# A change to a kernel

A Trainium2 kernel in raw Bass. Each change is traced through the code before it is run; then its result is given, and at the end why.

## The inputs

From the reference program:

~~~python
kernel_name = 'mk_conv_preact_d4_conv_nchw8_r4_adc212'
~~~

The reference program's inputs, by name, type and shape:

~~~text
x: float32 [2, 8, 256, 256]
L0_conv_w1: float32 [8, 256, 1024]
L0_conv_b1: float32 [8, 1024]
L0_conv_w2: float32 [8, 1024, 256]
L0_conv_b2: float32 [8, 256]
L1_conv_weight: float32 [8, 8, 3, 3]
L1_conv_bias: float32 [8]
L2_conv_w1: float32 [8, 256, 1024]
L2_conv_b1: float32 [8, 1024]
L2_conv_w2: float32 [8, 1024, 256]
L2_conv_b2: float32 [8, 256]
L3_conv_w1: float32 [8, 256, 1024]
L3_conv_b1: float32 [8, 1024]
L3_conv_w2: float32 [8, 1024, 256]
L3_conv_b2: float32 [8, 256]
~~~

## The kernel

This version passes the check below. Parts that the changes do not touch are left out, as marked.

~~~python
from contextlib import ExitStack
import concourse.bass as bass
import concourse.mybir as mybir
F32 = mybir.dt.float32
F32R = mybir.dt.float32r
ALU = mybir.AluOpType
ACT = mybir.ActivationFunctionType
AX = mybir.AxisListType
B, C, N, D, H = 2, 8, 256, 256, 1024
PART = 128
DC = D // PART
NC = N // PART
TOK = B * N
HT = H // PART
NPAIR = C // 2
LAYERS = 3
EXPERTS = LAYERS * C
BCOLS = C * HT + C * DC
GN_EPS = 1e-5
RING = 4
GROUPS = 2
SPAN = PART // GROUPS
SQUARE = 32
NSQ = PART // SQUARE
KS = 3
ROWS = PART // C
OUTR = ROWS - (KS - 1)
NBLK = -(-D // OUTR)
DP = OUTR * (NBLK - 1) + ROWS
NP = N + 2
TILES = -(-NBLK // 2)
CRING, HRING = 4, 3
BEHIND = 4
BANKS = 3
BOTH = tuple(range(B))
HALVED = (C - 1, C)
PASSES = [(E, bs) for E in range(EXPERTS) for bs in (((0,), (1,)) if E in HALVED else (BOTH,))]
UNITS = HT * len(PASSES)
FINAL = len(PASSES) - 1
def pass_of(E, b):
    return next(p for p, (e, bs) in enumerate(PASSES) if e == E and b in bs)
def first_pass(E):
    return pass_of(E, 0)
def last_pass(E):
    return pass_of(E, B - 1)
def unit(p, t):
    return HT * p + t
def halved(p):
    return len(PASSES[p][1]) == 1
def width(p):
    return N * len(PASSES[p][1])
SPLITS = [(p, b) for p, (E, bs) in enumerate(PASSES) for b in bs]
def split_no(p, b):
    return SPLITS.index((p, b))
def evicted_by(p):
    return DC * (p + 1)
PA, PB, PC, PD = (pass_of(E, b) for E in HALVED for b in range(B))
def split_steps():
    at = {}
    for p, b in SPLITS[2:]:
        if p == PD:
            at[unit(PC, 6)] = (p, b)
        elif p != PC:
            at[unit(p - 1, (4 if p == 2 else 2) + 2 * b)] = (p, b)
    return at
AHEAD = 2
def chunk(E, k):
    return (0, 1, 4, 2, 3, 5, 6, 7)[k] if E == 0 else k
def split_by(E, k):
    return 8 * E + [chunk(E, i) for i in range(8)].index(k) + 1
def weight_steps():
    at = {0: [(0, 2)], 1: [(0, 3), (0, 4)], 2: [(0, 5), (0, 6)], 3: [(0, 7)]}
    for E in range(1, EXPERTS):
        p = first_pass(E) - 1
        steps = [unit(p, t) for t in range(HT)]
        if E == 1:
            steps = [3, 4, 4, 5, 5, 6, 7, 7]
        elif E == C:
            steps = [unit(q, t) for q in (PA, PB) for t in (1, 3, 5, 7)]
        elif E == C + 1:
            steps = [unit(PC, 7)] + [unit(PD, t) for t in range(1, 8)]
        for k, u in enumerate(steps):
            at.setdefault(u, []).append((E, k))
    return at
SPLIT_AT = split_steps()
WEIGHTS_AT = weight_steps()
TURNS = (9, 11, 13, 15, 25, 27, 29, 31)
READ_BACK = {5: (0,), 6: (1, 2), 7: (3,), 8: (4, 5)}
LAST = dict(evict=0, sums=1, aggregate=1, mean=3, eps=5, scale=6)
FIRST = dict(sums=13, aggregate=13, mean=14, eps=15, scale=16, split=17, round=18)
def usual(p, sums):
    return dict(sums=sums, aggregate=unit(p, 1), mean=unit(p, 3), variance=unit(p, 5), eps=unit(p, 6), scale=unit(p, 7))
JOBS = [
    ((0,), BOTH, -1, {}),
    ((2,), BOTH, -1, dict(aggregate=7, mean=8, variance=10, eps=10, scale=11)),
    ((4,), BOTH, -1, usual(2, {4: unit(2, 0)})),
    ((6,), BOTH, -1, usual(4, {6: unit(4, 0)})),
    ((0, 2, 4), BOTH, 0, usual(PA, {0: unit(3, 0), 2: unit(5, 0), 4: unit(PA, 0)})),
    ((6,), (0,), 0, dict(early=unit(PA, 6), sums={6: unit(PB, 2)}, aggregate=unit(PB, 2), mean=unit(PB, 3),
                         variance=unit(PB, 4), eps=unit(PB, 4), scale=unit(PB, 5))),
    ((6,), (1,), 0, dict(early=unit(PB, 6))),
    ((0,), (0,), 0.5, {}),
    ((0,), (1,), 0.5, dict(sums={0: unit(PC, 2)}, aggregate=unit(PC, 2), mean=unit(PC, 4), variance=unit(PC, 5),
                           eps=unit(PC, 5), scale=unit(PC, 5))),
    ((2,), BOTH, 0.5, usual(PD, {2: unit(PD, 0)})),
    ((4, 6), BOTH, 0.5, usual(pass_of(10, 0), {6: unit(pass_of(9, 0), 4), 4: unit(pass_of(10, 0), 0)})),
    ((0, 2, 4), BOTH, 1, dict(sums={0: unit(pass_of(11, 0), 0), 2: unit(pass_of(13, 0), 0),
                                    4: unit(pass_of(14, 0), 3)},
                              aggregate=unit(pass_of(14, 0), 4), mean=unit(pass_of(14, 0), 5),
                              variance=unit(pass_of(14, 0), 6), eps=unit(pass_of(14, 0), 7),
                              scale=unit(pass_of(15, 0), 0))),
    ((6,), BOTH, 1, usual(pass_of(20, 0), {6: unit(pass_of(20, 0), 0)})),
]
SECOND_SUMS = 3
SECOND_TURN = 3
PAIRS = 3
NJOBS = len(JOBS)
LAST_CONV_JOB = {b: max(J for J, (_, bs, of, _) in enumerate(JOBS) if of == 0 and b in bs) for b in range(B)}
LAST_JOB = LAST_CONV_JOB[B - 1]
FIRST_JOB = LAST_JOB + 1
def jobs_at(stage, u):
    return [J for J, job in enumerate(JOBS) if job[3].get(stage) == u]
def made_by(E):
    return (-1, 0.5, 1)[E // C]
def place(of):
    return (-1, 0, 0.5, 1).index(of)
def job_of(E, b):
    e = E % C
    return next(J for J, job in enumerate(JOBS) if job[2] == made_by(E) and e - e % 2 in job[0] and b in job[1])
def weighed(J):
    return sum(len(job[0]) * len(job[1]) for job in JOBS[:J])
def rows_back(k):
    d, end = OUTR * k, min(OUTR * (k + 1), D)
    j = 1
    parts = []
    while d < end:
        n = min(end, (d // SPAN + 1) * SPAN) - d
        parts.append((j, n, d // PART, d % PART // SPAN, d % SPAN))
        d, j = d + n, j + n
    return parts
PIECES_BACK = sum(len(rows_back(k)) for k in range(NBLK))
def blocks(q):
    b, i = divmod(q, TILES)
    first = 4 * (i // 2) + i % 2
    return b, slice(first, min(first + 3, NBLK), 2)
def blocks_in(q):
    own = blocks(q)[1]
    return range(own.start, own.stop, own.step)
def tile_width(q):
    return len(blocks_in(q))
assert sorted(k for q in range(TILES) for k in blocks_in(q)) == list(range(NBLK))
def build(nc, x, w1, b1, w2, b2, cw, cb, out):
    x1_dram = nc.dram_tensor("x1_scratch", (C, DP, TOK), F32, kind="Internal").ap()
    with ExitStack() as ctx:
        def sb(name, shape, dt=F32, where=ctx):
            return where.enter_context(nc.sbuf_tensor(name, shape, dt))
        def bank(name):
            return ctx.enter_context(nc.psum_tensor(name, [PART, 512], F32))
        def sem(name):
            return ctx.enter_context(nc.semaphore(name))
# ... lines 161 to 163 left out
        XT = sb("XT", [PART, DC, C, B, N])
        W1raw = sb("W1raw", [PART, DC, H])
        W2raw = sb("W2raw", [PART, HT, D])
# ... lines 167 to 170 left out
        XN = sb("XN", [PART, DC, B, N])
        Xh = sb("Xh", [PART, 2, DC, B, N], F32R)
        Xl = sb("Xl", [PART, 2, DC, B, N], F32R)
        ident = sb("ident", [PART, PART])
# ... lines 175 to 177 left out
        bias1_rows = sb("bias1_rows", [C * HT, LAYERS, PART])
# ... lines 179 to 182 left out
        BN = sb("BN", [PART, NPAIR, B, 2, 6])
        MV = sb("MV", [PART, PAIRS, B, 2])
        DM = sb("DM", [PART, PAIRS, B])
        SQ = sb("SQ", [PART, PAIRS, B])
        Q = sb("Q", [PART, PAIRS, B])
        VE = sb("VE", [PART, PAIRS, B])
        NEG = sb("NEG", [PART, LAYERS + 1, NPAIR, 2, B])
        RS = sb("RS", [PART, LAYERS + 1, NPAIR, B])
        CST = sb("CST", [PART, B])
        shift = sb("shift", [PART, NPAIR])
        shifted = sb("shifted", [PART, C, NPAIR])
        CB = sb("CB", [PART, C, B])
# ... lines 195 to 216 left out
        BAND = sb("BAND", [PART, KS, ROWS, C], F32R)
        sb("spare_mid", [PART, 320])
        with ExitStack() as use:
            NAT = sb("NAT", [PART, NPAIR, B, 2, NC, D], F32, use)
        with ExitStack() as use:
            XFIN = sb("XFIN", [PART, 2, DC, B, N], F32, use)
            OUTT = sb("OUTT", [PART, B, NC * D], F32, use)
        XC = sb("XC", [PART, B, NBLK, NP])
        HR = sb("HR", [PART, 2, TOK])
# ... lines 226 to 228 left out
        ACC = [[bank(f"ACC_{i}_{m}") for m in range(DC)] for i in range(2)]
        STAT = bank("STAT")
        TR = bank("TR")
        ROT = [ACC[1][0], ACC[1][1], ACC[0][0], ACC[0][1]]
        x_first = [sem(f"x_first{i}") for i in range(2 * B)]
# ... lines 234 to 237 left out
        w1_in, w2_in, bias_in, conv_in = sem("w1_in"), sem("w2_in"), sem("bias_in"), sem("conv_in")
# ... lines 239 to 241 left out
        bias_moved, bias_tr, bias1_t, bias2_t = sem("bias_moved"), sem("bias_tr"), sem("bias1_t"), sem("bias2_t")
        bn_done, mv_done, mean_mm, dm_done = sem("bn_done"), sem("mv_done"), sem("mean_mm"), sem("dm_done")
# ... lines 244 to 246 left out
        whi, wlo = sem("whi"), sem("wlo")
# ... lines 248 to 259 left out
        x2_in = [sem(f"x2_in{b}") for b in range(B)]
# ... lines 261 to 264 left out
        def wait(eng, s, value):
            if value > 0:
                eng.wait_ge(s, value)
        def of_job(J, t):
            es, bs, _, _ = JOBS[J]
            return t[:, 0:len(es), bs[0]:bs[-1] + 1]
        def stat(J, i):
            return of_job(J, STAT[:, PAIRS * B * i:PAIRS * B * (i + 1)].rearrange("p (k b) -> p k b", b=B))
        def kept(J, t):
            es, bs, of, _ = JOBS[J]
            return t[:, place(of), es[0] // 2:es[0] // 2 + len(es)]
        def acc(p, m):
            return ACC[p % 2][m][:, 0:width(p)]
        def conv_bank(q):
            return (ACC[PC % 2] + [TR])[q % BANKS]
        def w1_loaded(E):
            return 16 * min(E, C - 1) + 16 * GROUPS * max(E + 1 - C, 0)
        def w2_columns(w, E):
            return w.rearrange("p t (c g i) -> p (t c) g i", c=DC, g=GROUPS)
        def w2_stored(w, E):
            if E < C or E == EXPERTS - 1:
                return w2_columns(w, E)
            return w.rearrange("p t (c i g) -> p (t c) g i", c=DC, g=GROUPS)
        def bank_of(i):
            return ROT[i % 4 if i < 6 else i % 2]
        def evacuated(i):
            return (in_evac_dve, i // 2 - 2) if i % 2 == 0 else (in_evac_act, i // 2 + 3)
        def stored(e):
            return 16 * NSQ * e
        def same_slot(p):
            E, bs = PASSES[p]
            return [pass_of(E - 2, b) for b in bs] if E >= 2 else []
        @block.sync
        def _(sp):
            def load_second(e):
                for b in range(B):
                    sp.dma_start(NAT[:, 1, b, e], x[b, 2 + e].rearrange("(c p) d -> p c d", p=PART)
                                 ).then_inc(x_second[e], 16)
            def load_squares(g, e):
                for b in range(B):
                    for k in range(NSQ):
                        own = x[b, 2 * g + e, 0, SQUARE * k:SQUARE * (k + 1)]
                        runs = bass.AP(tensor=own.tensor, offset=own.offset,
                                       ap=[[N // SQUARE * D, SQUARE], [PART, N // SQUARE * DC], [1, SQUARE]])
                        sp.dma_start(NAT[SQUARE * k:SQUARE * (k + 1), g, b, e].rearrange("p c d -> p (c d)")
                                     .rearrange("p (a r) -> p a r", r=SQUARE), runs).then_inc(x_in[g], 16)
            def load_biases():
                for f in range(LAYERS):
                    sp.dma_start(bias1_rows[:, f, :], b1[f].rearrange("e (t p) -> (e t) p", p=PART)).then_inc(bias_in, 16)
                    sp.dma_start(bias2_rows[C * DC * f:C * DC * (f + 1)], b2[f].rearrange("e (c p) -> (e c) p", p=PART)
                                 ).then_inc(bias_in, 16)
            def load_w1(E):
                f, e = divmod(E, C)
                wait(sp, wlo, split_by(E - 1, 3) if E else 0)
                if f == 0:
                    sp.dma_start(W1raw[:], w1[f][e].rearrange("(c p) h -> p c h", p=PART)).then_inc(w1_in, 16)
                    return
                for g in range(GROUPS):
                    sp.dma_start(W1raw[g:PART:GROUPS], w1[f][e].rearrange("(c g i) h -> g i c h", g=GROUPS, i=SPAN)[g]
                                 ).then_inc(w1_in, 16)
            def load_w2(E):
                f, e = divmod(E, C)
                wait(sp, wlo, 8 * E)
                sp.dma_start(W2raw[:], w2[f][e].rearrange("(t p) d -> p t d", p=PART)).then_inc(w2_in, 16)
            for e in range(2):
                sp.dma_start(NAT[:, 0, 0, e], x[0, e].rearrange("(c p) d -> p c d", p=PART)).then_inc(x_first[B * e], 16)
            for hh in range(2):
                sp.dma_start(W1raw[:, :, 512 * hh:512 * hh + 512],
                             w1[0][0][:, 512 * hh:512 * hh + 512].rearrange("(c p) h -> p c h", p=PART)
                             ).then_inc(w1_first[hh], 16)
                if hh == 0:
                    load_biases()
                    for i in range(2 * B):
                        sp.wait_ge(x_first[i], 16)
                    load_second(0)
                sp.dma_start(W2raw[:, HT // 2 * hh:HT // 2 * (hh + 1)],
                             w2[0][0][H // 2 * hh:H // 2 * (hh + 1)].rearrange("(t p) d -> p t d", p=PART)
                             ).then_inc(w2_first[hh], 16)
            load_second(1)
            load_w1(1)
            load_w2(1)
            load_squares(2, 0)
            load_w1(2)
            load_squares(2, 1)
            load_w2(2)
            def load_conv():
                for i in range(C):
                    sp.dma_start(conv_rep[i:PART:C], cw[:, i].rearrange("o a b -> o (a b)").unsqueeze(0)
                                 .broadcast_to([ROWS, C, KS * KS])).then_inc(conv_in, 16)
                sp.dma_start(conv_out[:], cw.rearrange("o i a b -> o (i a b)").unsqueeze(0)
                             .broadcast_to([ROWS, C, C * KS * KS])).then_inc(conv_in, 16)
                sp.dma_start(conv_bias[:], cb.unsqueeze(0).broadcast_to([PART, C])).then_inc(conv_in, 16)
            def store_x1(e, bs, done):
                sp.wait_ge(evicted, evicted_by(pass_of(e, bs[-1])))
                cols = slice(bs[0] * N, (bs[-1] + 1) * N)
                rows = x1_dram[e, :, cols].rearrange("r (b n) -> r b n", n=N)
                for i, b in enumerate(bs):
                    sp.dma_start(rows[1:D + 1, i].rearrange("(c p) n -> p c n", p=PART), XT[:, :, e, b]
                                 ).then_inc(done, 16)
                    sp.dma_start(rows[D + 1:DP, i], XT[PART - 1:PART, DC - 1, e, b].unsqueeze(1)
                                 .broadcast_to([1, DP - D - 1, N])).then_inc(done, 16)
                sp.dma_start(rows[0:1], XT[0:1, 0, e, bs[0]:bs[-1] + 1]).then_inc(done, 16)
            def load_xc(e, bs, stored, value, done):
                if e == 0:
                    sp.wait_ge(in_turned, B * C // 2)
                sp.wait_ge(stored, value)
                for b in bs:
                    first = x1_dram[e, 0:ROWS, b * N:(b + 1) * N]
                    windows = bass.AP(tensor=first.tensor, offset=first.offset,
                                      ap=[[TOK, ROWS], [OUTR * TOK, NBLK], [1, N]])
                    sp.dma_start(XC[e:PART:C, b, :, 1:N + 1], windows).then_inc(done, 16)
            def give_back(q):
                b, own = blocks(q)
                sp.wait_ge(cadded, q + 1)
                for j, n, c, g, i in rows_back(own.start):
                    sp.dma_start(XT[GROUPS * i + g:GROUPS * (i + n):GROUPS, c, :, b],
                                 XC[j * C:(j + n) * C, b, own.start, 1:N + 1]).then_inc(x2_in[b], 16)
            for E in range(3, C + 1):
                store_x1(E - 3, BOTH, x1_out)
# ... lines 384 to 436 left out
        def _(pool):
            nc.gpsimd.memset(ident[:], 0.0).then_inc(diag_zero, 1)
            nc.gpsimd.memset(ones_mean[:], 1.0 / PART).then_inc(consts, 1)
            nc.gpsimd.memset(half[:], -0.5).then_inc(consts, 1)
# ... lines 441 to 453 left out
            def rstd(J):
                es, bs, of, _ = JOBS[J]
                pool.wait_ge(ve_done, J + 1)
                nc.gpsimd.tensor_tensor(kept(J, RS)[:, :, bs[0]:bs[-1] + 1], of_job(J, VE), of_job(J, half), ALU.pow
                                        ).then_inc(rs_done, 1)
            def double_edges(b):
                pool.wait_ge(xc_in, 16 * B * (C - 1))
                pool.wait_ge(xc_last[b], 16)
                nc.gpsimd.tensor_copy(XC[:, b, :, 0:1], XC[:, b, :, 1:2]).then_inc(pads, 1)
                nc.gpsimd.tensor_copy(XC[:, b, :, NP - 1:NP], XC[:, b, :, N:N + 1]).then_inc(pads, 1)
                pool.wait_ge(pads, 2 + 2 * b)
            for J in range(NJOBS):
                rstd(J)
                if J == 0:
                    pool.wait_ge(bias_in, 16 * 2 * LAYERS)
                    nc.gpsimd.tensor_copy(bias2_apart[:].rearrange("r (i g) -> r g i", g=GROUPS),
                                          bias2_rows[:].rearrange("r (g i) -> r g i", g=GROUPS)).then_inc(bias_moved, 1)
# ... lines 471 to 474 left out
        def _(act):
            def x_evac(i):
                e, b = divmod(i, B)
                act.wait_ge(in_tr, i + 1)
                src = bank_of(i)
                nc.scalar.activation(XT[:, :, e, b], src[:].rearrange("p (c n) -> p c n", c=DC), ACT.Copy
                                     ).then_inc(in_evac_act, 1)
            def w_hi(E, k):
                par, free = E % 2, HT * (last_pass(E - 2) + 1) if E >= 2 else 0
                k = chunk(E, k)
                if k < 4:
                    hh, c = divmod(k, DC)
                    if E == 0:
                        act.wait_ge(w1_first[hh], 16)
                    else:
                        act.wait_ge(w1_in, w1_loaded(E))
                    wait(act, g1_done, free)
                    at = slice(hh * 512, hh * 512 + 512)
                    dst, src = W1h[:, par, c, at], W1raw[:, c, at]
                else:
                    if E == 0:
                        act.wait_ge(w2_first[(k - 4) // 2], 16)
                    else:
                        act.wait_ge(w2_in, 16 * E)
                    wait(act, g2_done, free)
                    at = slice(2 * (k - 4), 2 * (k - 4) + 2)
                    dst, src = w2_stored(W2h[:, par, at], E), w2_columns(W2raw[:, at], E)
                nc.scalar.activation(dst, src, ACT.Copy).then_inc(whi, 1)
            def x_hi(p, b):
                E = PASSES[p][0]
                par = E % 2
                act.wait_ge(xn_done, split_no(p, b) + 1)
                if E >= 2:
                    act.wait_ge(g1_done, HT * (pass_of(E - 2, b) + 1))
                nc.scalar.activation(Xh[:, par, :, b], XN[:, :, b], ACT.Copy).then_inc(xhi, 1)
            def gelu(u):
# ... lines 511 to 514 left out
                wait(act, hlo, u - 1)
                act_of_layer = ACT.Gelu if f == LAYERS - 1 else ACT.Gelu_apprx_tanh
                col = HT * e + t
                nc.scalar.activation(HR[:, u % 2, 0:n], G1[u % 2][:, 0:n], act_of_layer,
# ... lines 519 to 523 left out
            def conv_high(q):
                b, own = blocks(q)
                w = tile_width(q)
                if q == 0:
                    act.wait_ge(prep, 5 + KS + KS * (KS + 2))
                if q % TILES == 0:
                    act.wait_ge(pads, 2 + 2 * b)
                    act.wait_ge(cst_done, 2 + 2 * b)
                wait(act, conv_mm, q - HRING + 1)
                nc.scalar.activation(Ch[:, q % HRING, 0:w], XC[:, b, own], ACT.Copy, scale=CST[:, b:b + 1]
                                     ).then_inc(chi, 1)
            def give_back(q):
                b, own = blocks(q)
                if tile_width(q) < 2:
                    return
                act.wait_ge(cadded, q + 1)
                for j, n, c, g, i in rows_back(blocks_in(q)[-1]):
                    nc.scalar.dma_start(XT[GROUPS * i + g:GROUPS * (i + n):GROUPS, c, :, b],
                                        XC[j * C:(j + n) * C, b, blocks_in(q)[-1], 1:N + 1]).then_inc(x2_in[b], 16)
            for e in range(2):
                nc.scalar.dma_start(NAT[:, 0, 1, e], x[1, e].rearrange("(c p) d -> p c d", p=PART)
                                    ).then_inc(x_first[B * e + 1], 16)
            act.wait_ge(consts, 2)
            nc.scalar.activation(gelu_table[:], half[:, 0], ACT.Gelu_apprx_tanh)
            for i in range(4):
                x_evac(i)
            for k in range(2):
                w_hi(0, k)
            x_hi(0, 0)
            act.wait_ge(bias_tr, LAYERS)
            nc.scalar.activation(BT1[:], TR[:, 0:LAYERS * C * HT].rearrange("p (f c) -> p f c", f=LAYERS), ACT.Copy
                                 ).then_inc(bias1_t, 1)
            x_evac(4)
            act.wait_ge(bias1_t, 1)
            for u in range(UNITS):
                p, t = divmod(u, HT)
                E = PASSES[p][0]
                if u == unit(PC, 0):
                    for q in range(B * TILES):
                        conv_high(q)
                        if q >= BEHIND:
                            give_back(q - BEHIND)
                        if q == FIRST["round"]:
                            x_hi(PC, 0)
                    for q in range(B * TILES - BEHIND, B * TILES):
                        give_back(q)
                gelu(u)
                for weight in WEIGHTS_AT.get(u, ()):
                    w_hi(*weight)
                if u in SPLIT_AT:
                    x_hi(*SPLIT_AT[u])
                if u == SECOND_TURN:
                    x_evac(6)
            act.wait_ge(final_done, 1)
            act.wait_ge(out_st[0], stored(C - 1))
            nc.scalar.activation(OUTT[:, 0], ACC[FINAL % 2][0][:], ACT.Copy
                                 ).then_inc(out_evac, 1)
        @block.vector
        def _(dve):
            def x_evac(i):
                e, b = divmod(i, B)
                dve.wait_ge(in_tr, i + 1)
                nc.vector.tensor_copy(XT[:, :, e, b], bank_of(i)[:].rearrange("p (c n) -> p c n", c=DC)
                                      ).then_inc(in_evac_dve, 1)
            def turn_in(g, i):
                e, b = divmod(i, B)
                if i == 0:
                    dve.wait_ge(x_in[g], 16 * 2 * B * NSQ)
                src = NAT[:, g, b, e].rearrange("p c d -> p (c d)").rearrange("p (s c r) -> p c s r", c=DC, r=SQUARE)
                for c in range(DC):
                    ins = nc.vector.transpose(XT[:, c, 2 * g + e, b].rearrange("p (i s) -> p s i", i=SQUARE), src[:, c])
                ins.then_inc(in_turned, 1)
            summed, fixed = [0], [0]
            def sums_of_rows(g, i):
                e, b = divmod(i, B)
                dve.wait_ge(*((x_first[i], 16) if g == 0 else (x_second[e], 16 * B)))
                nc.vector.bn_stats(BN[:, g, b, e], NAT[:, g, b, e].rearrange("p c d -> p (c d)")).then_inc(bn_done, 1)
                summed[0] += 1
            def sums(J, e, channels=(0, 1)):
                _, bs, of, _ = JOBS[J]
                for b in bs:
                    for i in channels:
                        if of == -1:
                            dve.wait_ge(in_turned, 2 * e - 4)
                        if of == 0:
                            dve.wait_ge(evicted, evicted_by(pass_of(e + i, b)))
                        elif of == 0.5:
                            dve.wait_ge(x2_in[b], 16 * PIECES_BACK)
                        elif of == 1:
                            dve.wait_ge(evicted, evicted_by(pass_of(C + e + i, b)))
                        nc.vector.bn_stats(BN[:, e // 2, b, i], XT[:, :, e + i, b]).then_inc(bn_done, 1)
                        summed[0] += 1
                if of == 0.5:
                    dve.wait_ge(bn_done, summed[0])
                    for b in bs:
                        dve.wait_ge(cb_done, b + 1)
                        for i in channels:
                            at = BN[:, e // 2, b, i, 1:5:3]
                            nc.vector.tensor_scalar(at, at, CB[:, e + i, b:b + 1], None, ALU.add).then_inc(mean_fixed, 1)
                            fixed[0] += 1
            def aggregate(J):
                es, bs, of, _ = JOBS[J]
                dve.wait_ge(bn_done, summed[0])
                wait(dve, mean_fixed, fixed[0])
                for k, e in enumerate(es):
                    for b in bs:
                        nc.vector.bn_aggr(MV[:, k, b], BN[:, e // 2, b].rearrange("p i s -> p (i s)")).then_inc(mv_done, 1)
            def deviate(J):
                es, bs, of, _ = JOBS[J]
                mv = of_job(J, MV)
                dve.wait_ge(mean_mm, J + 1)
                nc.vector.tensor_tensor(of_job(J, DM), mv[:, :, :, 0], stat(J, 0), ALU.subtract).then_inc(dm_done, 1)
                neg = kept(J, NEG)[:, :, :, bs[0]:bs[-1] + 1]
                if of != 0.5:
                    nc.vector.tensor_scalar(neg[:, :, 0], stat(J, 0), -1.0, None, ALU.mult).then_inc(neg_done, 1)
                else:
                    bias = CB[:, es[0]:es[-1] + 2, bs[0]:bs[-1] + 1].rearrange("p (k i) b -> p k i b", i=2)
                    nc.vector.tensor_tensor(neg, bias, stat(J, 0).unsqueeze(2).broadcast_to([PART, len(es), 2, len(bs)]),
# ... lines 642 to 646 left out
            def add_eps(J):
                dve.wait_ge(var_mm, J + 1)
                wait(dve, rs_done, J)
                nc.vector.tensor_scalar(of_job(J, VE), stat(J, 1), GN_EPS, None, ALU.add).then_inc(ve_done, 1)
# ... lines 651 to 663 left out
            def norm(p, b):
                E = PASSES[p][0]
                J = job_of(E, b)
                l, g = place(made_by(E)), E % C // 2
                i = E % 2 if made_by(E) == 0.5 else 0
                dve.wait_ge(neg_done, J + 1)
                dve.wait_ge(rs_done, J + 1)
                nc.vector.tensor_scalar(XN[:, :, b], XT[:, :, E % C, b], NEG[:, l, g, i, b:b + 1],
                                        RS[:, l, g, b:b + 1], ALU.add, ALU.mult).then_inc(xn_done, 1)
            def round_at_once(p, b):
                E = PASSES[p][0]
                J = job_of(E, b)
                l, g = place(made_by(E)), E % C // 2
                dve.wait_ge(neg_done, J + 1)
                dve.wait_ge(rs_done, J + 1)
                nc.vector.tensor_scalar(Xh[:, E % 2, :, b], XT[:, :, E % C, b], NEG[:, l, g, 0, b:b + 1],
                                        RS[:, l, g, b:b + 1], ALU.add, ALU.mult).then_inc(xhi, 1)
            def x_lo(p, b):
                par = PASSES[p][0] % 2
                if p == 0:
                    dve.wait_ge(xn_done, b + 1)
                dve.wait_ge(xhi, split_no(p, b if p else B - 1) + 1)
                nc.vector.tensor_tensor(Xl[:, par, :, b], XN[:, :, b],
                                        Xh[:, par, :, b].bitcast(F32), ALU.subtract).then_inc(xlo, 1)
            def h_lo(u):
                n = width(u // HT)
                dve.wait_ge(hhi, u + 1)
                nc.vector.tensor_tensor(Hl[:, u % RING, 0:n], HR[:, u % 2, 0:n],
                                        Hh[:, u % RING, 0:n].bitcast(F32), ALU.subtract).then_inc(hlo, 1)
# ... lines 693 to 710 left out
            def turn_out(E, b):
                n = E - 2 * C
                dve.wait_ge(evicted, evicted_by(len(PASSES) - EXPERTS + E))
                wait(dve, out_st[b], stored(n))
                for c in range(DC):
                    dst = OUTT[:, b].rearrange("p (s c g o) -> p c s o g", c=DC, g=GROUPS, o=SQUARE // GROUPS)[:, c]
                    ins = nc.vector.transpose(dst, XFIN[:, E % 2, c, b].rearrange("p (i s) -> p s i", i=SQUARE))
                ins.then_inc(out_evac, 1)
            def add_final_bias():
                e = C - 1
                for m in range(DC):
                    at = XT[:, m, e]
                    nc.vector.tensor_scalar(at, at, BT2[:, LAYERS - 1, e, m:m + 1], None, ALU.add).then_inc(final_in, 1)
            def to_partitions(b):
                dve.wait_ge(neg_done, LAST_CONV_JOB[b] + 1)
                dve.wait_ge(rs_done, LAST_CONV_JOB[b] + 1)
                nc.vector.tensor_tensor(of_group[:], RS[:, place(0), :, b], group[:], ALU.mult).then_inc(cst_done, 1)
                dve.wait_ge(cst_done, 2 * b + 1)
                nc.vector.tensor_reduce(CST[:, b:b + 1], of_group[:], AX.X, ALU.add).then_inc(cst_done, 1)
# ... lines 730 to 776 left out
            def signs_everywhere():
                dve.wait_ge(signs_mm, 1)
                nc.vector.tensor_scalar(signs[:], STAT[:, 64:64 + C * NPAIR].rearrange("p (o g) -> p o g", o=C),
                                        float(C), None, ALU.mult).then_inc(signs_done, 1)
# ... lines 781 to 793 left out
            def conv_low(q):
                b, own = blocks(q)
                w = tile_width(q)
                dve.wait_ge(chi, q + 1)
                wait(dve, conv_mm, q - CRING + 1)
                nc.vector.scalar_tensor_tensor(Cl[:, q % CRING, 0:w], XC[:, b, own], CST[:, b:b + 1],
                                               Ch[:, q % HRING, 0:w].bitcast(F32), ALU.mult, ALU.subtract
                                               ).then_inc(clo, 1)
            def conv_add(q):
                b, own = blocks(q)
                w = tile_width(q)
                dve.wait_ge(conv_mm, q + 1)
                at = XC[:, b, own, 1:N + 1]
                nc.vector.scalar_tensor_tensor(at, conv_bank(q)[:, 0:w * N].rearrange("p (k n) -> p k n", k=w),
                                               conv_mean[:, 0:1], at, ALU.mult, ALU.add).then_inc(cadded, 1)
            def beside_tile(q):
# ... lines 810 to 821 left out
                if q == FIRST["sums"]:
                    sums(FIRST_JOB, 0)
                if q == FIRST["aggregate"]:
                    aggregate(FIRST_JOB)
                if q == FIRST["mean"]:
                    deviate(FIRST_JOB)
                if q == FIRST["eps"]:
                    add_eps(FIRST_JOB)
                if q == FIRST["scale"]:
                    norm(PC, 0)
                if q == FIRST["split"]:
                    x_lo(PC, 0)
            for i in range(2 * B):
                sums_of_rows(0, i)
            aggregate(0)
            deviate(0)
            add_eps(0)
# ... lines 839 to 844 left out
            for b in range(B):
                x_lo(0, b)
            x_evac(5)
            def take_biases():
                dve.wait_ge(bias_tr, LAYERS + 2)
                n = C * DC
                for f in range(LAYERS):
                    at = LAYERS * C * HT + (f if f == 0 else LAYERS + f) * n
                    nc.vector.tensor_copy(BT2[:, f], TR[:, at:at + n].rearrange("p (e m) -> p e m", e=C)
                                          ).then_inc(bias2_t, 1)
                dve.wait_ge(bias2_t, LAYERS)
            for u in range(UNITS):
                p, t = divmod(u, HT)
                E = PASSES[p][0]
                for J in jobs_at("aggregate", u):
                    if u not in JOBS[J][3].get("sums", {}).values():
                        aggregate(J)
                if u == unit(PC, 0):
                    conv_low(0)
                    for q in range(B * TILES):
                        if q + 1 < B * TILES:
                            conv_low(q + 1)
                        conv_add(q)
                        beside_tile(q)
                if t == 2 and p > 0 and p != PC:
                    evict(p - 1)
                for J in jobs_at("aggregate", u):
                    if "early" in JOBS[J][3]:
                        sums(J, JOBS[J][0][0], (1,))
                        aggregate(J)
                h_lo(u)
                for weight in WEIGHTS_AT.get(u, ()):
                    w_lo(*weight)
                for J in range(NJOBS):
                    es, bs, of, steps = JOBS[J]
                    if steps.get("early") == u:
                        sums(J, es[0], (0,))
                    if "early" not in steps:
                        for e in es:
                            if steps.get("sums", {}).get(e) == u:
                                sums(J, e)
                                if steps["aggregate"] == u:
                                    aggregate(J)
                    if steps.get("mean") == u:
                        deviate(J)
                    if steps.get("eps") == u:
                        add_eps(J)
                    if steps.get("scale") == u:
                        for b in range(B):
                            if J == LAST_CONV_JOB[b]:
                                to_partitions(b)
                if u + 1 in SPLIT_AT:
                    if SPLIT_AT[u + 1][0] == 2:
                        dve.wait_ge(*evacuated(7))
                        dve.wait_ge(*evacuated(8))
                    norm(*SPLIT_AT[u + 1])
                if u in SPLIT_AT:
                    x_lo(*SPLIT_AT[u])
                if u == SECOND_TURN:
                    x_evac(7)
                    take_biases()
                if SECOND_SUMS <= u < SECOND_SUMS + 2 * B:
                    sums_of_rows(1, u - SECOND_SUMS)
                for b in range(B):
                    if u == (unit(PB, 6), unit(PC, 1))[b]:
                        biases_of(b)
                if u == unit(FINAL - 1, 6):
                    add_final_bias()
                if E > 2 * C and t in (3, 5):
                    turn_out(E - 1, (t - 3) // 2)
                if u in TURNS:
                    turn_in(*divmod(TURNS.index(u) + 4 * B, 2 * B))
                if E == 5 and t == 6:
                    signs_and_means()
                if E == 6 and t in (5, 7):
                    (signs_of_pairs if t == 5 else signs_everywhere)()
                if E == 6 and t in (2, 4, 6):
                    band(t // 2 - 1)
            dve.wait_ge(final_done, B)
            dve.wait_ge(out_st[B - 1], stored(C - 1))
            nc.vector.tensor_copy(OUTT[:, B - 1], ACC[FINAL % 2][B - 1][:]
                                  ).then_inc(final_dve, 1)
        @block.tensor
        def _(pe):
            def x_transpose(i):
                e, b = divmod(i, B)
                if i < 2 * B:
                    pe.wait_ge(x_first[i], 16)
                else:
                    pe.wait_ge(x_second[e - 2], 16 * B)
                if i in (4, 5):
                    pe.wait_ge(in_evac_act, i - 3)
                elif i > 5:
                    pe.wait_ge(*evacuated(i - 1))
                dst = bank_of(i)
                for c in range(DC):
                    for r in range(NC):
                        at = c * N + r * PART
                        ins = nc.tensor.transpose(dst[:, at:at + PART],
                                                  NAT[:, e // 2, b, e % 2, r, c * PART:(c + 1) * PART], ident[:])
                ins.then_inc(in_tr, 1)
            def stay_busy(n):
                for _ in range(n):
                    nc.tensor.matmul(G1[1][:, 0:PART], ident[:], ones_mean[:], start=True, stop=True)
            def mean_over_partitions(J):
                pe.wait_ge(mv_done, weighed(J + 1))
                wait(pe, ve_done, J)
                nc.tensor.matmul(stat(J, 0), ones_mean[:], of_job(J, MV)[:, :, :, 0], start=True, stop=True
                                 ).then_inc(mean_mm, 1)
            def variance_over_partitions(J):
                pe.wait_ge(q_done, J + 1)
                pe.wait_ge(neg_done, J + 1)
                nc.tensor.matmul(stat(J, 1), ones_mean[:], of_job(J, Q), start=True, stop=True).then_inc(var_mm, 1)
            def g1(u):
                p, t = divmod(u, HT)
                E, bs = PASSES[p]
                par, n = E % 2, width(p)
# ... lines 962 to 965 left out
                    parts = [(w, Xh, c) for c in range(DC) for w in (W1l, W1h)] + [(W1h, Xl, c) for c in range(DC)]
                    pe.wait_ge(xhi, split_no(p, bs[-1]) + 1)
                    pe.wait_ge(wlo, split_by(E, 1))
                if t == HT // 2:
                    pe.wait_ge(wlo, split_by(E, 3))
                for i, (w, xx, c) in enumerate(parts):
                    if t == 0 and i == 2 * DC:
                        pe.wait_ge(xlo, split_no(p, bs[-1]) + 1)
                    rhs = xx[:, par, c, bs[0]:bs[-1] + 1].rearrange("p b n -> p (b n)")
                    ins = nc.tensor.matmul(G1[u % 2][:, 0:n], w[:, par, c, col], rhs,
                                           start=i == 0, stop=i == len(parts) - 1)
                ins.then_inc(g1_done, 1)
            def first_steps():
                pe.wait_ge(whi, 2)
                pe.wait_ge(xhi, B)
                for i, (w, xx) in enumerate(((W1h, Xh), (W1l, Xh), (W1h, Xl))):
                    if i == 1:
                        pe.wait_ge(wlo, split_by(0, 1))
                    elif i == 2:
                        pe.wait_ge(xlo, B)
                    for u in range(2):
                        for c in range(DC):
                            ins = nc.tensor.matmul(G1[u][:], w[:, 0, c, u * PART:(u + 1) * PART],
                                                   xx[:, 0, c].rearrange("p b n -> p (b n)"),
                                                   start=i == 0 and c == 0, stop=i == 2 and c == DC - 1)
                        if i == 2:
                            ins.then_inc(g1_done, 1)
            def g2(u):
                p, t = divmod(u, HT)
                E, par, n = PASSES[p][0], PASSES[p][0] % 2, width(p)
                pe.wait_ge(hhi, u + 1)
                if t % 2 == 0:
                    pe.wait_ge(wlo, split_by(E, 4 + t // 2))
                if t == 0:
                    wait(pe, evicted, evicted_by(p - 2))
                    if p == 0:
                        pe.wait_ge(in_evac_act, 2 * B)
                    if p == 1:
                        for i in (7, 8):
                            pe.wait_ge(*evacuated(i))
                    if p == PC:
                        pe.wait_ge(cadded, B * TILES)
                high, low = Hh[:, u % RING, 0:n], Hl[:, u % RING, 0:n]
                for m in range(DC):
                    col = slice(m * PART, (m + 1) * PART)
                    nc.tensor.matmul(acc(p, m), W2l[:, par, t, col], high, start=t == 0, stop=False)
                    nc.tensor.matmul(acc(p, m), W2h[:, par, t, col], high, start=False, stop=False)
                pe.wait_ge(hlo, u + 1)
                for m in range(DC):
                    col = slice(m * PART, (m + 1) * PART)
                    ins = nc.tensor.matmul(acc(p, m), W2h[:, par, t, col], low, start=False, stop=t == HT - 1)
                ins.then_inc(g2_done, 1)
            def final_residual(b):
                if b == 0:
                    pe.wait_ge(final_in, DC)
                    pe.wait_ge(evicted, evicted_by(FINAL - 2))
                for r in range(NC):
                    for c in range(DC):
                        at = r * D + c * PART
                        nc.tensor.matmul(ACC[FINAL % 2][b][:, at:at + PART].rearrange("p (g i) -> p i g", g=GROUPS),
                                         XT[:, c, C - 1, b, r * PART:(r + 1) * PART], ident[:],
                                         start=r == 0 and c == 0, stop=False, is_transpose=True)
            def final_g2(u):
                t = u % HT
# ... lines 1030 to 1034 left out
                for b in range(B):
                    for r in range(NC):
                        own = slice(b * N + r * PART, b * N + (r + 1) * PART)
                        for i, (high, w) in enumerate(((Hh, W2l), (Hh, W2h), (Hl, W2h))):
                            ins = nc.tensor.matmul(ACC[FINAL % 2][b][:, r * D:(r + 1) * D], high[:, u % RING, own],
                                                   w[:, par, t], start=False,
                                                   stop=t == HT - 1 and r == NC - 1 and i == 2)
                    if t == HT - 1:
                        ins.then_inc(final_done, 1)
                if t < HT - 1:
                    ins.then_inc(g2_done, 1)
            def conv_tile(q):
# ... lines 1047 to 1052 left out
                parts = [(xx, ring, kh) for xx, ring in ((Ch, HRING), (Cl, CRING)) for kh in range(KS)]
                for i, (xx, ring, kh) in enumerate(parts):
                    if i == KS:
                        pe.wait_ge(clo, q + 1)
                    ins = nc.tensor.matmul(conv_bank(q)[:, 0:w * N].rearrange("p (k n) -> p k n", k=w),
                                           BAND[:, kh].rearrange("p j o -> p (j o)"),
                                           xx[:, q % ring, 0:w, kh:kh + N], start=i == 0, stop=i == len(parts) - 1)
                ins.then_inc(conv_mm, 1)
            pe.wait_ge(consts, 3)
            stay_busy(5)
            for i in range(4):
                x_transpose(i)
            stay_busy(5)
            mean_over_partitions(0)
            stay_busy(3)
            variance_over_partitions(0)
            pe.wait_ge(bias_in, 16 * 2 * LAYERS)
            for f in range(LAYERS):
                nc.tensor.transpose(TR[:, f * C * HT:(f + 1) * C * HT], bias1_rows[:, f, :],
                                    ident[0:C * HT, 0:C * HT]).then_inc(bias_tr, 1)
            for i in (4, 5):
                x_transpose(i)
            stay_busy(2)
            first_steps()
            def turn_biases():
                n = LAYERS * C * DC
                pe.wait_ge(bias1_t, 1)
                pe.wait_ge(bias_moved, 1)
                for i, rows in enumerate((bias2_rows, bias2_apart)):
                    at = LAYERS * C * HT + i * n
                    nc.tensor.transpose(TR[:, at:at + n], rows[:], ident[0:n, 0:n]).then_inc(bias_tr, 1)
            for u in range(UNITS):
                p, t = divmod(u, HT)
                E = PASSES[p][0]
                if u == unit(PC, 0):
                    g2(u - 2)
                    conv_tile(0)
                    g2(u - 1)
                    for q in range(1, B * TILES):
                        conv_tile(q)
                        if q == LAST["mean"]:
                            mean_over_partitions(LAST_JOB)
                        if q == LAST["mean"] + 1:
                            variance_over_partitions(LAST_JOB)
                        if q == FIRST["mean"]:
                            pe.wait_ge(gelu_done, unit(PC, 0))
                            stay_busy(6)
                            mean_over_partitions(FIRST_JOB)
                        if q == FIRST["mean"] + 1:
                            variance_over_partitions(FIRST_JOB)
                if u >= 2:
                    g1(u)
                if p == FINAL and t >= 2:
                    final_g2(u - 2)
                elif u >= 2 and not (p == PC and t < 2):
                    g2(u - 2)
                if p == FINAL and t < B:
                    final_residual(t)
                if u == SECOND_TURN:
                    for i in (6, 7):
                        x_transpose(i)
                    turn_biases()
                for J in jobs_at("mean", u):
                    mean_over_partitions(J)
                for J in jobs_at("variance", u):
                    variance_over_partitions(J)
                if u == unit(6, 6):
                    pe.wait_ge(signs_done, 5)
                    nc.tensor.matmul(STAT[:, 64:64 + C * NPAIR], ones_mean[:],
                                     own_apart[:].rearrange("p o g -> p (o g)"), start=True, stop=True
                                     ).then_inc(signs_mm, 1)
                if u == unit(PA, 0):
                    pe.wait_ge(signs_done, 6)
            for u in (UNITS - 2, UNITS - 1):
                final_g2(u)
_INS = {"x": (B, C, N, D)}
# ... lines 1129 to 1132 left out
def kernel(**inputs):
# ... lines 1134 to 1138 left out
    for name, shape in _INS.items():
        arrays[f"in_{name}"] = np.ascontiguousarray(inputs[name])
        t[name] = nc.dram_tensor(f"in_{name}", shape, F32, kind="ExternalInput").ap()
    out = nc.dram_tensor("out_x", (B, C, N, D), F32, kind="ExternalOutput").ap()
# ... lines 1143 to 1148 left out
~~~

## The check

Each version is built for the chip and then run in the instruction-level simulator with its race detector on. The run must end, and the outputs must be finite and agree with the reference within bounds. A version can fail by a data race, a semaphore race, a deadlock, NaN or inf, wrong values, a read of memory that it has not written, or a refusal by the build. The simulator fills memory that was never written with NaN and refuses most reads of bytes that still belong to an earlier tile. The race detector takes semaphore waits and drains, with what follows from them, as order. Queue order serves between TensorE's matmuls and transposes, except in the row-tile case below; on another engine it does not order a compute instruction's write after an earlier compute instruction's read, whatever the distance. It also counts as data races, when nothing orders them, two engines on one PSUM bank and 32-partition quadrant, reads included; two matmuls from different row tiles of one tiling mode into one bank and quadrant; and two Pool instructions in which different Q7 cores both read or both write the same 16 partitions, the cores being counted from each operand's start partition. A wait on an engine's compute instruction covers its earlier compute instructions. Most reads of SBUF or PSUM bytes last written under another tensor's name are refused, padding included.

## Change 1, to the kernel above

~~~diff
--- before.py
+++ after.py
@@ -61,7 +61,8 @@
         if p == PD:
             at[unit(PC, 6)] = (p, b)
         elif p != PC:
-            at[unit(p - 1, (4 if p == 2 else 2) + 2 * b)] = (p, b)
+            first, apart = {2: (4, 2), PD + 2: (5, 1)}.get(p, (2, 2))
+            at[unit(p - 1, first + apart * b)] = (p, b)
     return at
 AHEAD = 2
 def chunk(E, k):
@@ -78,7 +79,7 @@
         elif E == C:
             steps = [unit(q, t) for q in (PA, PB) for t in (1, 3, 5, 7)]
         elif E == C + 1:
-            steps = [unit(PC, 7)] + [unit(PD, t) for t in range(1, 8)]
+            steps = [unit(PC, 7)] + [unit(PD, t) for t in (0, 1, 3, 5, 6)] + [unit(PD + 1, 0)] * 2
         for k, u in enumerate(steps):
             at.setdefault(u, []).append((E, k))
     return at
@@ -102,8 +103,9 @@
     ((0,), (0,), 0.5, {}),
     ((0,), (1,), 0.5, dict(sums={0: unit(PC, 2)}, aggregate=unit(PC, 2), mean=unit(PC, 4), variance=unit(PC, 5),
                            eps=unit(PC, 5), scale=unit(PC, 5))),
-    ((2,), BOTH, 0.5, usual(PD, {2: unit(PD, 0)})),
-    ((4, 6), BOTH, 0.5, usual(pass_of(10, 0), {6: unit(pass_of(9, 0), 4), 4: unit(pass_of(10, 0), 0)})),
+    ((2,), BOTH, 0.5, dict(aggregate=unit(PD + 1, 0), mean=unit(PD + 1, 1), variance=unit(PD + 1, 3),
+                           eps=unit(PD + 1, 3), scale=unit(PD + 1, 4))),
+    ((4, 6), BOTH, 0.5, usual(pass_of(10, 0), {6: unit(pass_of(9, 0), 6), 4: unit(pass_of(10, 0), 0)})),
     ((0, 2, 4), BOTH, 1, dict(sums={0: unit(pass_of(11, 0), 0), 2: unit(pass_of(13, 0), 0),
                                     4: unit(pass_of(14, 0), 3)},
                               aggregate=unit(pass_of(14, 0), 4), mean=unit(pass_of(14, 0), 5),
@@ -111,8 +113,9 @@
                               scale=unit(pass_of(15, 0), 0))),
     ((6,), BOTH, 1, usual(pass_of(20, 0), {6: unit(pass_of(20, 0), 0)})),
 ]
+SPREAD_JOB = 9
 SECOND_SUMS = 3
-SECOND_TURN = 3
+SECOND_TURN = (1, 2)
 PAIRS = 3
 NJOBS = len(JOBS)
 LAST_CONV_JOB = {b: max(J for J, (_, bs, of, _) in enumerate(JOBS) if of == 0 and b in bs) for b in range(B)}
@@ -333,14 +336,13 @@
                              w1[0][0][:, 512 * hh:512 * hh + 512].rearrange("(c p) h -> p c h", p=PART)
                              ).then_inc(w1_first[hh], 16)
                 if hh == 0:
+                    load_second(0)
                     load_biases()
-                    for i in range(2 * B):
-                        sp.wait_ge(x_first[i], 16)
-                    load_second(0)
+                else:
+                    load_second(1)
                 sp.dma_start(W2raw[:, HT // 2 * hh:HT // 2 * (hh + 1)],
                              w2[0][0][H // 2 * hh:H // 2 * (hh + 1)].rearrange("(t p) d -> p t d", p=PART)
                              ).then_inc(w2_first[hh], 16)
-            load_second(1)
             load_w1(1)
             load_w2(1)
             load_squares(2, 0)
@@ -550,10 +552,10 @@
             for k in range(2):
                 w_hi(0, k)
             x_hi(0, 0)
+            x_evac(4)
             act.wait_ge(bias_tr, LAYERS)
             nc.scalar.activation(BT1[:], TR[:, 0:LAYERS * C * HT].rearrange("p (f c) -> p f c", f=LAYERS), ACT.Copy
                                  ).then_inc(bias1_t, 1)
-            x_evac(4)
             act.wait_ge(bias1_t, 1)
             for u in range(UNITS):
                 p, t = divmod(u, HT)
@@ -572,7 +574,7 @@
                     w_hi(*weight)
                 if u in SPLIT_AT:
                     x_hi(*SPLIT_AT[u])
-                if u == SECOND_TURN:
+                if u == SECOND_TURN[0]:
                     x_evac(6)
             act.wait_ge(final_done, 1)
             act.wait_ge(out_st[0], stored(C - 1))
@@ -613,6 +615,16 @@
                             dve.wait_ge(evicted, evicted_by(pass_of(C + e + i, b)))
                         nc.vector.bn_stats(BN[:, e // 2, b, i], XT[:, :, e + i, b]).then_inc(bn_done, 1)
                         summed[0] += 1
+                if of == 0.5:
+                    fix_means(J, e, channels)
+            def sum_behind_conv(J, i):
+                e, b = divmod(i, B)
+                dve.wait_ge(x2_in[b], 16 * PIECES_BACK)
+                at = JOBS[J][0][0]
+                nc.vector.bn_stats(BN[:, at // 2, b, e], XT[:, :, at + e, b]).then_inc(bn_done, 1)
+                summed[0] += 1
+            def fix_means(J, e, channels):
+                _, bs, of, _ = JOBS[J]
                 if of == 0.5:
                     dve.wait_ge(bn_done, summed[0])
                     for b in bs:
@@ -857,6 +869,8 @@
                 p, t = divmod(u, HT)
                 E = PASSES[p][0]
                 for J in jobs_at("aggregate", u):
+                    if J == SPREAD_JOB:
+                        fix_means(J, JOBS[J][0][0], (0, 1))
                     if u not in JOBS[J][3].get("sums", {}).values():
                         aggregate(J)
                 if u == unit(PC, 0):
@@ -893,6 +907,8 @@
                         for b in range(B):
                             if J == LAST_CONV_JOB[b]:
                                 to_partitions(b)
+                if p == PD and t >= HT - 2 * B:
+                    sum_behind_conv(SPREAD_JOB, t - HT + 2 * B)
                 if u + 1 in SPLIT_AT:
                     if SPLIT_AT[u + 1][0] == 2:
                         dve.wait_ge(*evacuated(7))
@@ -900,7 +916,7 @@
                     norm(*SPLIT_AT[u + 1])
                 if u in SPLIT_AT:
                     x_lo(*SPLIT_AT[u])
-                if u == SECOND_TURN:
+                if u == SECOND_TURN[1]:
                     x_evac(7)
                     take_biases()
                 if SECOND_SUMS <= u < SECOND_SUMS + 2 * B:
@@ -975,11 +991,17 @@
                     ins = nc.tensor.matmul(G1[u % 2][:, 0:n], w[:, par, c, col], rhs,
                                            start=i == 0, stop=i == len(parts) - 1)
                 ins.then_inc(g1_done, 1)
+            def turn_first_biases():
+                pe.wait_ge(bias_in, 16 * 2 * LAYERS)
+                for f in range(LAYERS):
+                    nc.tensor.transpose(TR[:, f * C * HT:(f + 1) * C * HT], bias1_rows[:, f, :],
+                                        ident[0:C * HT, 0:C * HT]).then_inc(bias_tr, 1)
             def first_steps():
                 pe.wait_ge(whi, 2)
                 pe.wait_ge(xhi, B)
                 for i, (w, xx) in enumerate(((W1h, Xh), (W1l, Xh), (W1h, Xl))):
                     if i == 1:
+                        turn_first_biases()
                         pe.wait_ge(wlo, split_by(0, 1))
                     elif i == 2:
                         pe.wait_ge(xlo, B)
@@ -1062,14 +1084,11 @@
             stay_busy(5)
             for i in range(4):
                 x_transpose(i)
-            stay_busy(5)
+            stay_busy(1)
             mean_over_partitions(0)
             stay_busy(3)
             variance_over_partitions(0)
-            pe.wait_ge(bias_in, 16 * 2 * LAYERS)
-            for f in range(LAYERS):
-                nc.tensor.transpose(TR[:, f * C * HT:(f + 1) * C * HT], bias1_rows[:, f, :],
-                                    ident[0:C * HT, 0:C * HT]).then_inc(bias_tr, 1)
+            stay_busy(2)
             for i in (4, 5):
                 x_transpose(i)
             stay_busy(2)
@@ -1108,9 +1127,9 @@
                     g2(u - 2)
                 if p == FINAL and t < B:
                     final_residual(t)
-                if u == SECOND_TURN:
-                    for i in (6, 7):
-                        x_transpose(i)
+                if u in SECOND_TURN:
+                    x_transpose(6 + SECOND_TURN.index(u))
+                if u == SECOND_TURN[1]:
                     turn_biases()
                 for J in jobs_at("mean", u):
                     mean_over_partitions(J)
~~~

### Trace

1. Hunks in order.
 - `split_steps`: pass PD+2 = 12 splits at units 93 and 94 (were 90, 92).
 - `weight_steps`, E=9: chunks at units 79, 80, 81, 83, 85, 86, 88, 88.
 - `JOBS[9]`: sums leave the table; aggregate 88, mean 89, variance and eps 91, scale 92. Job 10's sums for channel 6 move to unit 94.
 - `SPREAD_JOB = 9`; `SECOND_TURN = (1, 2)`.
 - SP: x_first waits removed, `load_second` moved earlier.
 - ACT: `x_evac(4)` before BT1; `x_evac(6)` at unit 1.
 - DVE: `sum_behind_conv`, `fix_means`, their calls; `x_evac(7)` and `take_biases` at unit 2.
 - PE: bias transposes move into `first_steps`; `stay_busy` counts; transposes 6 and 7 at units 1 and 2; `turn_biases` at 2.

2. Numbering. HALVED=(7,8), so PA=7, PB=8, PC=9, PD=10; E=9 is pass 11 (units 88..95), E=10 is pass 12 (96..103). Counting JOBS from 0, the entry `(2,), BOTH, 0.5` is index 9, so `SPREAD_JOB` names it.

3. SP's removed waits. Does anything rely on x_first arriving before `load_second`? Those DMAs write `NAT[:, 1]`, first written here. Readers wait themselves: `pe.wait_ge(x_first[i], 16)`, `pe.wait_ge(x_second[e - 2], 16 * B)`, and DVE's waits in `sums_of_rows`. Each x_second[e] gets two DMAs, 32, and is waited at 32, so partial counts cannot pass. XC may take NAT's space later, but `load_xc(0)` waits for in_turned 8 on DVE, which comes after both `sums_of_rows` groups.

4. Start-up cycle? ACT runs evac 0..3, two w_hi, `x_hi(0,0)`, evac 4 (in_tr 5), then waits bias_tr 3. PE transposes 4 and 5 before `first_steps`; transpose 4 needs only in_evac_act 1 and x_second[0]. In `first_steps` PE waits whi 2 and xhi 2, both available without BT1 as far as printed (DVE lines 839 to 844 are left out). It then waits bias_in 96, which only DMAs raise, and transposes. ACT is released; gelu(0) follows. No cycle.

5. Do bias transposes inside open groups spoil G1? They write TR, columns 0..191, a different bank from `G1[u]`. The Trainium skill's PSUM page confines the clearing to the bank containing the output, so the G1 sums keep accumulating. Later writes to TR wait `bias1_t`, after ACT's read. K=64 rows at partition 0 is the same operand form as before the move.

6. Transposes 6 and 7. `bank_of(6)` = ACC[1][0], last read by evac 4; `evacuated(5)` = (in_evac_act, 5), the fifth ACT evacuation, which is evac 4. `bank_of(7)` = ACC[1][1], last read by evac 5; `evacuated(6)` = (in_evac_dve, 1), which is evac 5. Both close. ACT's evac 6 at unit 1 waits in_tr 7; PE issues transpose 6 at unit 1, with no g1 or g2 yet in the loop. DVE's evac 7 at unit 2 waits in_tr 8: PE has g1(2) and g2(0) first. g2(0) waits hhi 1, hlo 1 and wlo `split_by(0,4)` = 3, all supplied by unit 0; in_evac_act 4 is met. DVE needs hhi 3 for h_lo(2), from g1(2), issued before transpose 7. No loop.

7. `take_biases` waits bias_tr 5, given by `turn_biases` at PE unit 2 after transpose 7; it needs bias1_t and Pool's bias_moved, both early. DVE then reads TR after the last write. g2 for p=1 still waits evacuations 7 and 8, so ACC[1] is safe, and norm(2, ·) at units 11 and 13 keeps its waits. `stay_busy` only writes G1[1] on PE's own queue before `start=True`.

8. Weights, E=9. k=3 at 83 gives wlo 76 before g1(92); k=1 at 80 gives 74 before g1(88). g2(88) needs 77 (k=4, unit 85), g2(90) 78 (unit 86), g2(92) 79 and g2(94) 80, both made at unit 88 while PE runs g2(92) at unit 94. At unit 88 the list is (9,6), (9,7), (10,0): the E=9 entries are appended first, so wlo counts stay in order. `load_w2(10)` waits wlo 80, now met at unit 88; its first reader, k=4, is at unit 92. `load_w1(10)` waits 76, at unit 83, and is read at 88. SP's order around these is left out (lines 384 to 436).

9. Weight slot reuse: `w_hi(9,6)` waits g2_done 72; `w_hi(10,0)` waits g1_done 88, all of pass 10's g1, already issued by PE before g1(88). W2raw refill waits wlo 80, after both readers.

10. `sum_behind_conv`. Units 84..87 give i=0..3, (e,b) = (0,0),(0,1),(1,0),(1,1). It waits `x2_in[b]` at 16·PIECES_BACK, so give-back DMAs have landed. The bn_stats shape and slot match `sums`: `BN[:, 1, b, e]`. The slot's earlier reader is job 4's bn_aggr; DVE's `deviate(4)` waits mean_mm, which PE gives after mv_done, so that read is ordered. All four slots of pair 1 are written before unit 88.

11. `fix_means` at unit 88 waits `bn_done` at summed[0], including the four new sums, and `cb_done`; then four adds, and `aggregate` waits mean_fixed. Could the correction apply twice? `sums` calls it only for its own channels, and job 9 has no sums key, so once. The nested name resolves when called, after definition. No other sums fall in 84..88.

12. Job 9 chain. MV's earlier reads in `deviate(8)` precede q_done, and `add_eps(8)` waits var_mm 9, which follows q_done (part of deviate is left out). PE mean at 89 waits mv_done from DVE unit 88; DVE deviates at 89; PE variance at 91 waits q_done and neg_done; DVE `add_eps` at 91 follows. Each wait points backwards. Job 10 aggregates at 97, after that.

13. Split of pass 12. norm(12,0) at 92 and norm(12,1) at 93 wait rs_done 10. XN's old reader x_lo(11,b) ran at 82 and 84; g1(88) waited its xlo, and DVE's h_lo(88) waited hhi after it, so the overwrite is ordered. At 93 DVE does norm(12,1), then x_lo(12,0), waiting ACT's x_hi at 93, which needs only the norm from 92. x_hi also waits g1_done 80 and 88. g1(96) comes after both splits. norm(13,0) at 97 follows h_lo(96), which implies xlo of pass 12. Closed.

14. Weighing: no step found a fault. The riskiest access is the spread bn_stats into BN pair 1 with the late correction, closed by `dve.wait_ge(bn_done, summed[0])` and aggregate's mean_fixed wait. Next is transpose 6 over ACC[1][0], closed by `pe.wait_ge(*evacuated(i - 1))`. The forecast is a pass, with residual doubt from hidden lines.

Verdict before the run: it passes the check (chance of passing: 86 in 100).

### Result

The version passed the check. It also gave the right result on a Trainium2 chip.

## Why change 1 passed

A near version failed with a data race:

~~~text
RaceCondition: Single-core race (core 0)
WRITE(W2raw) without proper synchronization with prior op READ(W2raw) which is DVE instruction #449, but this WRITE is only synchronized with DVE instructions through #447. The current op is SDMA packets on HWDGE queue of SP (qSPDynamicHW) engines 0,1,2,3,4,5,6,7,8,9,10,11,12,13,14,15 (#163 on engine 0).
Prior Instruction I-3419 : DVE TensorTensor wait:S[whi]>=80 out=[dt.float32r@W2l_set+3584:[[4096, 128], [128, 4], [1, 2], [2, 64]]] in=[dt.float32@W2raw_set+1536:[[2048, 128], [1, 512]], dt.float32@W2h_set+3584:[[4096, 128], [128, 4], [1, 2], [2, 64]]] op=AluOpType.subtract  update:S[wlo]++1
[cut]
~~~

From that version to this one:

~~~diff
--- before.py
+++ after.py
@@ -80,5 +80,5 @@
             steps = [unit(q, t) for q in (PA, PB) for t in (1, 3, 5, 7)]
         elif E == C + 1:
-            steps = [unit(PC, 7)] + [unit(PD, t) for t in (0, 1, 3, 5, 6)] + [unit(PD + 1, t) for t in (0, 1)]
+            steps = [unit(PC, 7)] + [unit(PD, t) for t in (0, 1, 3, 5, 6)] + [unit(PD + 1, 0)] * 2
         for k, u in enumerate(steps):
             at.setdefault(u, []).append((E, k))
~~~

The riskiest spot is the schedule of `weight_steps`. `load_w2(E)` guards W2raw only by a count, `wait(sp, wlo, 8 * E)`, so for E=10 wlo 80 must mean that all eight E=9 chunks have been split. E=10's own chunk 0 is placed at `unit(PD + 1, 0)` = 88.

In this version, `[unit(PD + 1, 0)] * 2` puts (9,6) and (9,7) at unit 88. The loop over E appends them before (10,0), so they give wlo 79 and 80, and (10,0) gives 81.

In the near version (9,7) sat at unit 89. The order became (9,6), (10,0), (9,7), so (10,0) supplied wlo 80 and the refill was released one chunk early. The message fits: the unordered READ is at W2raw+1536, rows t=6 and 7, which is k=7, and its output W2l_set+3584 is the odd parity that E=9 uses. Instruction #449 is that split; #447 is likely (10,0) and the WRITE likely `load_w2(10)`, since the message names no E.

The original ended E=9's chunks at unit 87. The deciding rule comes from the code: a wait on a count holds whichever instruction makes the increment. The message confirms it.

The simulator passed and the chip run gave the right result.

The trace in hindsight. The forecast was right. Step 8 decided it: it lists unit 88 as "(9,6), (9,7), (10,0)" and ties that order to wlo 80 before the W2raw refill, the very point where the near version raced. Step 14 nevertheless ranks BN pair 1 and ACC[1][0] as riskiest and leaves this count out.

Step 7 is false in "g2 for p=1 still waits evacuations 7 and 8": `evacuated(7)` is in_evac_act 6 and `evacuated(8)` is in_evac_dve 2, that is `x_evac(6)` and `x_evac(7)`.

Step 4 leans on left-out DVE lines, step 8 on the hidden `w_lo` body and SP order, step 12 on the hidden part of `deviate`. The pass settles those doubts for this version.

To carry over. When chunks of work that share one counting semaphore are moved to later steps, list the increments in the order issued and check that no increment of the next group comes before the last of this group, since a wait on the count would then free the buffer early.
